# A change to a kernel

A Trainium2 kernel in raw Bass. Each change is traced through the code before it is run; then its result is given, and at the end why.

## The inputs

From the reference program:

~~~python
kernel_name = 'mk_adaln_d1_jaxref_r4_8c4886'
_drawn_inputs = setup_inputs
def setup_inputs(seed: int=0):
    np.random.seed(seed)
    _w = jnp.asarray
    def _L0_attn_setup():
        import jax, jax.numpy as jnp
        import numpy as np
        B, S, D = (4, 512, 256)
        key = jax.random.key(seed)
        k1, k2 = jax.random.split(key)
        x = jax.random.normal(k1, (B, S, D), dtype=jnp.float32)
        W = jax.random.normal(k2, (2 * D, D), dtype=jnp.float32) * 0.02
        return {'x': x, 'W': W}
    _L0_attn_in = _L0_attn_setup()
    def _L0_ffn_setup():
        import jax, jax.numpy as jnp
        import numpy as np
        H = 256
        I = 128
        E = 32
        TOP_K = 6
        N_GROUP = 8
        TOPK_GROUP = 4
        SCALE = 2.5
        N_SHARED = 2
        SI = I * N_SHARED
        B, S = (2, 256)
        key = jax.random.key(seed)
        ks = jax.random.split(key, 8)
        x = jax.random.normal(ks[0], (B, S, H), jnp.float32)
        gate_weight = jax.random.normal(ks[1], (E, H), jnp.float32) * 0.02
        e_score_correction_bias = jax.random.normal(ks[2], (E,), jnp.float32) * 0.01
        experts_gate_up = jax.random.normal(ks[3], (E, 2 * I, H), jnp.float32) * 0.02
        experts_down = jax.random.normal(ks[4], (E, H, I), jnp.float32) * 0.02
        shared_gate_w = jax.random.normal(ks[5], (SI, H), jnp.float32) * 0.02
        shared_up_w = jax.random.normal(ks[6], (SI, H), jnp.float32) * 0.02
        shared_down_w = jax.random.normal(ks[7], (H, SI), jnp.float32) * 0.02
        return {'x': x, 'gate_weight': gate_weight, 'e_score_correction_bias': e_score_correction_bias, 'experts_gate_up': experts_gate_up, 'experts_down': experts_down, 'shared_gate_w': shared_gate_w, 'shared_up_w': shared_up_w, 'shared_down_w': shared_down_w}
    _L0_ffn_in = _L0_ffn_setup()
    _L0_c = _w((lambda *s: np.random.randn(*s).astype(np.float32) * 0.05)(8, 256))
    _L0_wmod = _w((lambda *s: np.random.randn(*s).astype(np.float32) * 0.05)(256, 6 * 256) * 256 ** (-0.5))
    _d = {'L0_attn_x': _L0_attn_in['x'], 'L0_attn_W': _L0_attn_in['W'], 'L0_ffn_gate_weight': _L0_ffn_in['gate_weight'], 'L0_ffn_e_score_correction_bias': _L0_ffn_in['e_score_correction_bias'], 'L0_ffn_experts_gate_up': _L0_ffn_in['experts_gate_up'], 'L0_ffn_experts_down': _L0_ffn_in['experts_down'], 'L0_ffn_shared_gate_w': _L0_ffn_in['shared_gate_w'], 'L0_ffn_shared_up_w': _L0_ffn_in['shared_up_w'], 'L0_ffn_shared_down_w': _L0_ffn_in['shared_down_w'], 'L0_c': _L0_c, 'L0_wmod': _L0_wmod}
    _x0 = _d['L0_attn_x']
    _d['L0_attn_x'] = jax.random.normal(jax.random.fold_in(jax.random.key(seed), 1), (8, 512, 256), dtype=_x0.dtype)
    del _x0
    return _d
def setup_inputs(seed=0):
    import zlib
    import numpy as np
    out = dict(_drawn_inputs(seed))
    spreads = {}
    factors = {'L0_ffn_gate_weight': 8.0,
     'L0_ffn_e_score_correction_bias': 8.0,
     'L0_ffn_experts_gate_up': 8.0,
     'L0_ffn_experts_down': 8.0,
     'L0_ffn_shared_gate_w': 8.0,
     'L0_ffn_shared_up_w': 8.0,
     'L0_ffn_shared_down_w': 8.0}
    for name, (base, spread) in spreads.items():
        noise = np.random.default_rng([zlib.crc32(name.encode()), seed]).standard_normal(out[name].shape)
        drawn = base * np.exp(spread * noise) if base else spread * noise
        out[name] = jnp.asarray(drawn.astype(out[name].dtype))
    for name, factor in factors.items():
        out[name] = (out[name] * factor).astype(out[name].dtype)
    return out
~~~

## The kernel

This version passes the check below. Parts that the changes do not touch are left out, as marked.

~~~python
from contextlib import ExitStack
import concourse.bass as bass
from concourse import mybir
P = 128
ALU = mybir.AluOpType
ACT = mybir.ActivationFunctionType
AX = mybir.AxisListType
F32 = mybir.dt.float32
BF16 = mybir.dt.bfloat16
I32 = mybir.dt.int32
U32 = mybir.dt.uint32
I16 = mybir.dt.int16
LN_EPS = 1e-5
MIN_GATE = 0.25
MASKED = -1e30
NO_VALUE, CHOSEN = -3e38, -2e38
N_GROUP, TOPK_GROUP, TOP_K, ROUTE_SCALE = 8, 4, 6, 2.5
SA, CA, GA, SB, CB, GB = range(6)
# ... lines 19 to 25 stand in the diff
    E = gateT.shape[1]
    I = dnT.shape[1]
    SI = sdnT.shape[0]
    KD = D // P
    KI = SI // P
    NT = S // P
    T = B * S
    NM = 6 * D
    EG = E // N_GROUP
    CAP = T + P
    ROWS = E * CAP + P
    DEST, WEIGHT, ROW = D, D + E // 2, D + E // 2 + E
    BLOCKS = T * TOP_K // P + E
    NH = -(-BLOCKS // P)
# ... lines 40 to 46 stand in the diff
    FIRST_SUM = 16
    HALF_TURNS = NT // TILES
    SUMMED = (BLOCKS // XG - FIRST_SUM) // HALF_TURNS
    assert NH == 2 and E == PADS * (FULL // XG - PAD_TURN) and E == 1 << 5 and P == 1 << 7
    assert all(done_by(b) <= XG * (FIRST_SUM + HALF_TURNS * b - 2) for b in range(SUMMED))
    assert FIRST_SUM + HALF_TURNS * SUMMED == BLOCKS // XG and FULL < XG * FIRST_SUM
    with ExitStack() as ctx:
        def sb(name, shape, dt=F32):
            return ctx.enter_context(nc.sbuf_tensor(name, shape, dt))
        def sem(name):
            return ctx.enter_context(nc.semaphore(name))
        xs = sb("xs", [P, B * NT, D])
        gu_s = sb("gu_s", [P, KD, E, 2 * I])
        dn_s = sb("dn_s", [P, E, D])
        shared = sb("shared", [P, KD * 2 * SI + KI * D])
        sgu_s = shared[:, 0:KD * 2 * SI].rearrange("p (k n) -> p k n", k=KD)
        sdn_s = shared[:, KD * 2 * SI:].rearrange("p (k n) -> p k n", k=KI)
        gb_all = sb("gb_all", [P, B, D])
# ... lines 65 to 69 left out
        before = sb("before", [P, N_GROUP, N_GROUP])
# ... lines 71 to 86 left out
        probs = [early(S) for p in (0, 1)]
# ... lines 88 to 94 left out
        ga_all = sb("ga_all", [P, B, D])
        pad = sb("pad", [P, ROW])
        st = sb("st", [P, 2 * NT, 6])
        mv = sb("mv", [P, 2 * NT, 2])
        shift = sb("shift", [P, 2 * NT])
        modT = sb("modT", [P, 4, KD, B])
# ... lines 101 to 107 stand in the diff
        h2T = sb("h2T", [P, KD, S])
        negmax = sb("negmax", [P, NT])
# ... lines 110 to 116 stand in the diff
            "p (t g o) -> p t g o", t=NT, g=N_GROUP)
        by_experts = lambda at: routing[:, at:at + NT * E].rearrange("p (t e) -> p t e", t=NT)
        cgt, ceq = by_pairs(0), by_pairs(256)
        sfc, scores, weight, place_of, chosen_so_far = (by_experts(512 + NT * E * n) for n in range(5))
        gs = sb("gs", [P, NT, N_GROUP])
# ... lines 122 to 127 left out
        pos = [sb(f"pos{p}", [P, NT, TOP_K], I32) for p in (0, 1)]
        tsum = sb("tsum", [P, NT])
        ENTRIES = B * E
        count_i = routing[:, 0:ENTRIES + E].bitcast(I32).rearrange("p (b e) -> p b e", e=E)
        cum = routing[:, 0:ENTRIES]
        count = routing[:, 288:288 + ENTRIES + E].rearrange("p (b e) -> p b e", e=E)
        pick = routing[:, 288:288 + ENTRIES + 1]
        number = routing[:, 576:576 + ENTRIES]
        ahead = routing[:, 832:832 + ENTRIES]
        hit = ahead
        first = routing[:, 1088:1088 + ENTRIES + 1]
# ... lines 139 to 146 left out
        base_i = sb("base_i", [P, E], I32)
        expert_row = ga_all[0:1, 0, 0:NH * P].bitcast(I32)
        start_row = ga_all[0:1, 1, 0:NH * P].bitcast(I32)
        hT_row, KT_row = (buf[:].rearrange("p k s -> p (k s)") for buf in (hT, KT))
        values_row = V[:, 2:NT, :].rearrange("p t d -> p (t d)")
# ... lines 152 to 159 stand in the diff
        hs = [h2T[:, 0, P * (n + 2):P * (n + 3)] for n in (0, 1)]
        hsT = [h2T[:, 1, P * n:P * (n + 1)] for n in (0, 1)]
        dest = [sb(f"place{n}", [P, 1], I32) for n in range(XG)]
        wmod_s = gu_s[:, 0, 0:KD * NM // (2 * I), :].rearrange("p a n -> p (a n)").rearrange(
            "p (k n) -> p k n", k=KD)
        gate_dram = nc.dram_tensor("gate_dram", [2, B, D], F32)
        sorted_dram = nc.dram_tensor("sorted_dram", [ROWS, ROW], F32)
        y_dram = nc.dram_tensor("y_dram", [T * TOP_K, D], F32)
# ... lines 168 to 170 left out
        MODT = {SA: 0, CA: 1, SB: 2, CB: 3}
# ... lines 172 to 243 left out
        xg_loaded = [sem(f"xg_loaded{n}") for n in range(XG)]
# ... lines 245 to 248 left out
        hs_ready = sem("hs_ready")
        hs_turned = sem("hs_turned")
        hsT_ready = sem("hsT_ready")
        y_mm = sem("y_mm")
# ... lines 253 to 261 stand in the diff
        tile_gated = sem("tile_gated")
        rows_summed = sem("rows_summed")
        paired = sem("paired")
        summed = sem("summed")
        gated = sem("gated")
        out_ready = sem("out_ready")
        out_stored = sem("out_stored")
        waits_apart = sem("waits_apart")
        def apart(eng):
            eng.sem_inc(waits_apart, 1)
# ... lines 272 to 294 left out
        def run_blocks(eng, stages, skew, head, begin_turn=None, later=None, between=None, in_turn=None):
            deep = max(skew)
            nothing = lambda *at: None
            begin_turn, later, between, in_turn = (f or nothing for f in (begin_turn, later, between, in_turn))
            def one(r, q, k):
                for stage, s in zip(stages, skew):
                    if isinstance(r, int) and not 0 <= r - s < BLOCKS:
                        continue
                    stage(r - s, q + (k - s) // XG, (k - s) % XG, k - s)
            for q in range(head):
                begin_turn(q)
                for k in range(XG):
                    one(XG * q + k, q, k)
                    between(XG * q + k)
            with eng.Fori(head, FULL // XG) as q:
                begin_turn(q)
                for k in range(XG):
                    one(XG * q + k, q, k)
            later()
            with eng.Fori(FULL // XG, FIRST_SUM) as q:
                begin_turn(q)
                for k in range(XG):
                    one(XG * q + k, q, k)
            with eng.Fori(0, SUMMED) as b:
                for half in range(HALF_TURNS):
                    q = HALF_TURNS * b + (FIRST_SUM + half)
                    begin_turn(q)
                    for k in range(XG):
                        one(XG * q + k, q, k)
                        in_turn(b, half, k)
            if deep:
                begin_turn(BLOCKS // XG)
            for r in range(BLOCKS, BLOCKS + deep):
# ... lines 328 to 345 stand in the diff
            eng.dma_start(out.rearrange("b s d -> (b s) d")[bass.ds(n * P, P), :], tile_of(xs, 0, n)
                          ).then_inc(out_stored, 16)
        block = ctx.enter_context(nc.Block())
        @block.sync
        def _(sp):
# ... lines 351 to 353 left out
            for b in range(2):
                sp.dma_start(xs[:, NT * b:NT * (b + 1), :],
# ... lines 356 to 364 left out
            sp.dma_start(ga_all[:], gate_dram[0].partition_broadcast(P)).then_inc(ga_loaded, 16)
            for b in range(2, B):
                sp.dma_start(xs[:, NT * b:NT * (b + 1), :],
                             x[b].rearrange("(t p) d -> p t d", p=P)).then_inc(x_rest_loaded, 16)
            sp.dma_start(gb_all[:], gate_dram[1].partition_broadcast(P)).then_inc(gb_loaded, 16)
# ... lines 370 to 374 left out
            down_weights = lambda some: sp.dma_start(dn_s[:, some, :], dnT[some].rearrange("e p n -> p e n")
# ... lines 376 to 382 left out
            for p in (0, 1):
                sp.wait_ge(scattered[p], 16 * NT * TOP_K * (LEVELS // 2))
# ... lines 385 to 388 left out
            def first_rows_of_turn(q):
                _, regs = nc.values_load_multi_w_load_instructions(
                    start_row[0:1, bass.ds(q * XG, XG)], (mybir.EngineType.SP,), min_val=0, max_val=ROWS - P)
                first_row.update(enumerate(regs))
                if isinstance(q, int) and q < PAD_TURN:
                    return
                if pads_left:
                    sp.wait_ge(base_ready, 1)
                    _, last_rows = nc.values_load_multi_w_load_instructions(
                        base_i[0:1, bass.ds(PADS * (q - PAD_TURN), PADS)], (mybir.EngineType.SP,), min_val=0,
                        max_val=ROWS - P)
                    for row in last_rows:
                        sp.dma_start(sorted_dram[bass.ds(row, P), :], pad[:]).then_inc(padded, 16)
            def load_rows(i, q, n, at):
                if isinstance(i, int) and i == 6:
                    sp.wait_ge(attended, NT * B)
                if isinstance(i, int) and i == 7:
                    sp.wait_ge(share_hidden, KI * B)
                if not (isinstance(i, int) and i < XG):
                    sp.wait_ge(xg_turned, i - XG + 1)
                    apart(sp)
                    sp.wait_ge(hs_ready, i - XG + 1)
                    apart(sp)
                sp.dma_start(xg[n], sorted_dram[bass.ds(first_row[at], P), :]).then_inc(xg_loaded[n], 16)
            def last_rows_and_table():
                pads_left.clear()
                sp.wait_ge(padded, 16 * (E + 1))
                for p in (0, 1):
# ... lines 417 to 433 stand in the diff
                sp.dma_start(yt[k], outputs_of(LEFT + k)).then_inc(y_loaded[k], 16)
            sp.wait_ge(out_stored, 16 * B * NT)
        @block.gpsimd
        def _(pool):
# ... lines 438 to 448 left out
            g.iota(dest0[:], [[(P - 1) * TOP_K, NT]], base=0, channel_multiplier=TOP_K, **iota)
# ... lines 450 to 462 left out
            def scatter(b, p, tiles, columns=range(TOP_K)):
# ... lines 464 to 467 left out
                for t in tiles:
                    for j in columns:
                        g.indirect_dma_start(
                            out=sorted_dram[:, :], out_offset=bass.IndirectOffsetOnAxis(
                                ap=pos[p][:, t, j:j + 1].bitcast(U32), axis=0),
                            in_=rows[p][:, t, :], in_offset=None).then_inc(scattered[p], 16)
            def front(b, m, p):
                pass
            def attention(b, m, p, late, more):
                if not (isinstance(b, int) and b < 2):
                    scatter(b - 2, p, LATER)
                if late:
# ... lines 480 to 483 left out
            LAST_AT = {PIECES_AT + c * 5 // 2: c for c in range(NT * TOP_K)}
            assert max(LAST_AT) < FULL - 2 * XG
            def scatter_outputs(i, q, n, at):
# ... lines 487 to 490 left out
                g.indirect_dma_start(
                    out=y_dram[:, :], out_offset=bass.IndirectOffsetOnAxis(ap=dest[n][:, 0:1].bitcast(U32), axis=0),
                    in_=yb[n], in_offset=None, bounds_check=T * TOP_K - 1, oob_is_err=False
                    ).then_inc(y_scattered[n], 16)
                if isinstance(i, int) and i in LAST_AT:
                    c = LAST_AT[i]
                    scatter(B - 1, (B - 1) % 2, [c // TOP_K], [c % TOP_K])
            run_blocks(pool, [scatter_outputs], [0], FULL // XG - 1)
        @block.tensor
        def _(pe):
# ... lines 501 to 523 left out
            for j, n in enumerate((GA, GB)):
# ... lines 525 to 550 left out
            def back(source, bank_of, tiles):
                for t in tiles:
                    for k in range(KD):
                        at = D * (t % 2) + P * k
# ... lines 555 to 562 left out
            def share(b, c, to=2):
                if c == 0:
                    pe.wait_ge(V_ready, 2 * (b + 1) + 2 if not (isinstance(b, int) and b == B - 1) else 2 * B)
                elif to == 2:
                    pe.wait_ge(share_hidden, KI * b + c)
                for n in range(2):
                    for k in range(KD):
                        last = mm(bank[to + n][:], sgu_s[:, k, SI * n + P * c:SI * n + P * (c + 1)], h2T[:, k, :],
                                  start=(k == 0), stop=(k == KD - 1))
                last.then_inc(share_mm, 1)
# ... lines 573 to 576 left out
            def share_out(b):
                pe.wait_ge(share_hidden, KI * b + KI)
# ... lines 579 to 592 left out
            def turn_table(bank_of, columns):
                for c in columns:
                    for j, values in enumerate((table_e, table_r)):
                        at = P * (j * len(columns) + c - columns[0])
# ... lines 597 to 605 left out
            def attention(b, m, p, late, more):
# ... lines 607 to 644 left out
                if late:
                    pe.wait_ge(share_hidden, KI * b)
# ... lines 647 to 653 left out
                if late:
# ... lines 655 to 683 left out
            share(B - 1, 0)
            pe.wait_ge(o_scaled, NT * B)
            share(B - 1, 1, to=4)
# ... lines 687 to 691 left out
            expert_reg = [pe.alloc_register(f"expert{n}") for n in range(XG)]
            def load_expert(i, q, n, at):
                pe.reg_load(expert_reg[n], expert_row[0:1, bass.ds(i, 1)])
            def turn_rows(i, q, n, at):
# ... lines 696 to 700 left out
            def up(i, q, n, at):
                e = pe.snap(expert_reg[n], min_val=0, max_val=E - 1)
                pe.wait_ge(xgT_ready, i + 1)
                if isinstance(i, int) and i == 0:
                    pe.wait_ge(share_hidden, KI * (B - 1) + 1)
                for k in range(KD):
                    last = mm(bank[2 + n % 2][:, 0:2 * I], xgT[n % 2][:, P * k:P * (k + 1)],
                              gu_s[:, k, bass.ds(e, 1), :].rearrange("p a n -> p (a n)"), start=(k == 0),
                              stop=(k == KD - 1))
                last.then_inc(gu_mm, 1)
            def turn_hidden(i, q, n, at):
                pe.wait_ge(hs_ready, i + 1)
                if isinstance(i, int) and i == 0:
                    pe.wait_ge(share_hidden, KI * B)
                if not (isinstance(i, int) and i <= TABLE_TURNED):
                    pe.wait_ge(table_loaded, 2)
                nc.tensor.transpose(bank[4 + n % 2][:, 0:P], hs[n % 2], ident[:]).then_inc(hs_turned, 1)
                if isinstance(i, int) and i == TABLE_TURNED:
# ... lines 719 to 721 left out
            def down(i, q, n, at):
                e = pe.snap(expert_reg[n], min_val=0, max_val=E - 1)
# ... lines 724 to 727 left out
                if isinstance(i, int) and i == RANKS_AT:
                    rank_of(B - 1, rest[:, 0:NT * E], rest[:, NT * E:NT * E + E])
                if isinstance(i, int) and i == RANKS_AT + 2:
                    pe.wait_ge(rank_read, B)
                if isinstance(i, int) and 2 <= i - PIECES_AT < NT + 2:
                    pe.wait_ge(piece_gated, i - PIECES_AT - 1)
                if isinstance(i, int) and 0 <= i - PIECES_AT < NT:
# ... lines 735 to 741 stand in the diff
                for j in range(PE_ROWS):
                    last = mm(bank[k][:, 0:D], ident[:], y_row[k][j], start=(j == 0), stop=(j == PE_ROWS - 1))
                last.then_inc(rows_summed, 1)
            run_tiles(pe, [sum_rows])
        @block.scalar
        def _(act):
# ... lines 748 to 751 left out
            def normal(b, slot, ready):
                for t in range(NT):
                    a(normal_x[:, t, :], tile_of(xs, b, t), ACT.Identity, bias=shift[:, slot + t:slot + t + 1],
# ... lines 755 to 769 left out
            def return_h(b, p):
                if not (isinstance(b, int) and b < 2):
                    act.wait_ge(o_scaled, NT * (b - 1))
                for c, n in enumerate((6, 7)):
                    act.wait_ge(h_returned, 2 * b + c + 1)
                    copy(h[p][:, 2 * c:2 * c + 2, :].rearrange("p a d -> p (a d)"), bank[n][:]).then_inc(h_ready, 1)
            def return_rows(b, p, m):
                if not (isinstance(b, int) and b < 2):
                    act.wait_ge(scattered[p], 16 * NT * TOP_K * m)
                for c in range(2):
                    act.wait_ge(rows_returned, 2 * b + c + 1)
                    copy(rows[p][:, 2 * c:2 * c + 2, 0:D], bank[c][:].rearrange("p (a d) -> p a d", a=2)
                         ).then_inc(h2_ready, 1)
            def modulate(out, source, b, k, scale, offset):
                one = lambda n: modT[:, MODT[n], k, bass.ds(b, 1)]
                return a(out, source, ACT.Identity, bias=one(offset), scale=one(scale))
# ... lines 786 to 802 left out
            def share(b, c, to=2):
                if to != 2:
                    act.wait_ge(share_hidden, KI * b + c)
                act.wait_ge(share_mm, KI * b + c + 1)
                a(th[:], bank[to][:], ACT.Tanh, scale=0.5).then_inc(tanh_ready, 1)
            def attention(b, m, p, late, more):
# ... lines 809 to 822 left out
                if late:
                    share(b - 1, 0)
                copy_turned(0)
                exps(2)
                if late:
                    share(b - 1, 1)
# ... lines 829 to 852 left out
            share(B - 1, 0)
            share(B - 1, 1, to=4)
            def copy_rows(i, q, n, at):
# ... lines 856 to 859 left out
            def silu(i, q, n, at):
# ... lines 861 to 864 left out
            def copy_hidden(i, q, n, at):
# ... lines 866 to 869 left out
            def copy_out(i, q, n, at):
                act.wait_ge(y_mm, i + 1)
                if not (isinstance(i, int) and i < XG):
                    act.wait_ge(y_scattered[n], 16 * q)
                apart(act)
                copy(yb[n], bank[6 + n % 2][:, 0:D]).then_inc(y_ready, 1)
            def store_sums(b, half, k):
                if k == XG - 1:
                    for j in range(TILES):
# ... lines 879 to 885 stand in the diff
                store_tile(act, n)
            run_tiles(act, [store])
        @block.vector
        def _(dve):
# ... lines 890 to 892 left out
            link(v.tensor_scalar(sig_c[:], sig_c[:], 1.0, None, ALU.add))
            link(v.reciprocal(sig_c[:], sig_c[:]))
            v.tensor_tensor(silu_c[:], sig_c[:], cT_s[:], ALU.mult).then_inc(silu_c_steps, 1)
            dve.wait_ge(consts_ready, 1)
            STAT_STEPS = 5 + 3 * NEWTON
            def sums(b, tiles):
                for t in tiles:
                    last = v.bn_stats(st[:, t, :], tile_of(xs, b, t))
                return last
            def statistics(k, elements, tiles=range(NT)):
# ... lines 903 to 913 left out
                link(v.tensor_scalar(var, mv[:, 0:n, 1], LN_EPS, None, ALU.add))
                link(v.tensor_scalar(rs_i[:, 0:n], var.bitcast(I32), 1, None, ALU.logical_shift_right))
                link(v.tensor_scalar(y.bitcast(I32), rs_i[:, 0:n], -1.0, float(RSQRT_SEED), ALU.mult, ALU.add))
                for step in range(NEWTON):
                    link(v.tensor_tensor(rs_a[:, 0:n], y, y, ALU.mult))
                    link(v.scalar_tensor_tensor(out=rs_b[:, 0:n], in0=rs_a[:, 0:n], scalar=-0.5, in1=var,
                                                op0=ALU.mult, op1=ALU.mult))
                    link(v.scalar_tensor_tensor(out=y, in0=rs_b[:, 0:n], scalar=1.5, in1=y,
                                                op0=ALU.add, op1=ALU.mult))
                assert link.done[0] == STAT_STEPS, link.done
                v.scalar_tensor_tensor(out=shift[:, 0:n], in0=mv[:, 0:n, 0], scalar=-1.0, in1=y, op0=ALU.mult,
                                       op1=ALU.mult).then_inc(stats_ready, 1)
            def sum_ahead(b):
                for t in range(NT):
                    last = v.bn_stats(st[:, NT + t, :], tile_of(xs, b, t))
                last.then_inc(sums_ahead, 1)
            def turned_modulation(half):
                dve.wait_ge(modT_mm, half + 1)
                v.tensor_copy(modT[:, 2 * half], modT_bank[half][:, 0])
                v.tensor_scalar(modT[:, 2 * half + 1], modT_bank[half][:, 1], 1.0, None, ALU.add
                                ).then_inc(modT_ready, 1)
            def front(b, m, p):
# ... lines 936 to 938 left out
                link(v.tensor_scalar(sign, gate_bank[0:B, :], 0.0, 2.0, ALU.is_ge, ALU.mult))
                link(v.scalar_tensor_tensor(out=gates, in0=sign, scalar=1.0, in1=gate_bank[0:B, :], op0=ALU.subtract,
                                            op1=ALU.mult))
                link(v.tensor_scalar(gates, gates, MIN_GATE, None, ALU.max))
                v.scalar_tensor_tensor(out=gates, in0=sign, scalar=1.0, in1=gates, op0=ALU.subtract, op1=ALU.mult
                                       ).then_inc(gates_ready, 1)
            CHOOSE = 9
            def choose_groups(b, between=None):
                link = chain(dve, choose_steps, CHOOSE * b)
                dve.wait_ge(esig_ready, b + 1)
                link(v.tensor_scalar(esig[:], esig[:], 1.0, None, ALU.add))
                link(v.reciprocal(scores[:], esig[:]))
                link(v.tensor_tensor(sfc[:], scores[:], bias_s[:].to_broadcast([P, NT, E]), ALU.add))
                if between:
                    between()
                link(v.tensor_reduce(gs[:], sfc[:].rearrange("p t (g e) -> p t g e", e=EG), AX.X, ALU.max))
                pairs = [P, NT, N_GROUP, N_GROUP]
                other = gs[:].rearrange("p t (a o) -> p t a o", a=1).to_broadcast(pairs)
                this = gs[:].rearrange("p t (g a) -> p t g a", a=1).to_broadcast(pairs)
                v.tensor_tensor(cgt, other, this, ALU.is_gt)
                link(v.tensor_tensor(ceq, other, this, ALU.is_equal))
                link(v.tensor_tensor(ceq, ceq, before[:].rearrange("p (a g) o -> p a g o", a=1).to_broadcast(pairs),
                                     ALU.mult))
                link(v.tensor_tensor(cgt, cgt, ceq, ALU.add))
                link(v.tensor_reduce(rank[:], cgt, AX.X, ALU.add))
                link(v.tensor_scalar(rank[:], rank[:], float(TOPK_GROUP), None, ALU.is_lt))
                assert link.done[0] == CHOOSE, link.done
                v.tensor_tensor(masked[:, :, 0:E].rearrange("p t (g e) -> p t g e", e=EG),
                                sfc[:].rearrange("p t (g e) -> p t g e", e=EG),
                                rank[:].rearrange("p t (g a) -> p t g a", a=1)
                                .to_broadcast([P, NT, N_GROUP, EG]), ALU.mult).then_inc(sel_steps, 1)
            SELECT = 4
            def choose_experts(b, p):
                dve.wait_ge(sel_steps, SELECT * b + 1)
                apart(dve)
                for t in range(NT):
                    last = v.max(m8[:, t, :], masked[:, t, :])
                last.then_inc(sel_steps, 1)
                dve.wait_ge(sel_steps, SELECT * b + 2)
                v.memset(m8[:, :, TOP_K:8], NO_VALUE).then_inc(sel_steps, 1)
                dve.wait_ge(sel_steps, SELECT * b + 3)
                apart(dve)
                for t in range(NT):
                    last = v.match_replace(struck[:, t, :], m8[:, t, :], masked[:, t, :], CHOSEN)
                last.then_inc(sel_steps, 1)
                dve.wait_ge(sel_steps, SELECT * b + 4)
                v.tensor_scalar(sel[:], struck[:, :, 0:E], CHOSEN, None, ALU.is_equal).then_inc(sel_ready, 1)
# ... lines 986 to 992 left out
            def place(b, p):
# ... lines 994 to 1015 left out
                v.tensor_scalar(pos[p][:], p8[:, :, 0:TOP_K], -1.0, None, ALU.add).then_inc(pos_ready, 1)
            def share(b, c, to=2):
                dve.wait_ge(tanh_ready, KI * b + c + 1)
                if c == 0 and not (isinstance(b, int) and b == 0):
                    dve.wait_ge(share_added, b)
                    apart(dve)
                v.scalar_tensor_tensor(out=th[:], in0=th[:], scalar=1.0, in1=bank[to][:], op0=ALU.add, op1=ALU.mult
                                       ).then_inc(share_steps, 1)
                dve.wait_ge(share_steps, KI * b + c + 1)
                v.scalar_tensor_tensor(out=sh[:, c, :], in0=th[:], scalar=0.5, in1=bank[to + 1][:], op0=ALU.mult,
                                       op1=ALU.mult).then_inc(share_hidden, 1)
# ... lines 1027 to 1033 left out
            def add_share(b):
                dve.wait_ge(share_gated, b + 1)
                apart(dve)
                for c in range(NT // 2):
                    two = xs[:, bass.ds(NT * b + 2 * c, 2), :]
# ... lines 1039 to 1080 left out
            def write_column(piece, column):
# ... lines 1082 to 1086 left out
                table_link(v.scalar_tensor_tensor(out=table_e[:, column:column + 1], in0=level_f[:], scalar=-float(E),
                                                  in1=slot[:, 0:1], op0=ALU.mult, op1=ALU.add))
            def first_table():
# ... lines 1090 to 1099 left out
                dve.sem_inc(table_ready, 1)
            def take_table(turn, bank_of, columns, start, stop):
                dve.wait_ge(table_turned, turn)
                for j, row in enumerate((expert_row, start_row)):
                    at = P * j * len(columns)
                    last = v.tensor_copy(row[:, start:stop], bank_of[0:1, at:at + stop - start])
                last.then_inc(table_loaded, 1)
            def attention(b, m, p, late, more):
# ... lines 1108 to 1112 left out
                def output(i):
# ... lines 1114 to 1118 left out
                    v.scalar_tensor_tensor(out=t1, in0=attended_in(i)[:, 0:D], scalar=rinv[:, i:i + 1], in1=h[p][:, i, :],
                                           op0=ALU.mult, op1=ALU.add).then_inc(o_scaled, 1)
                    dve.wait_ge(o_scaled, NT * b + i + 1)
                    steps(v.tensor_tensor(t2[i % 2], t1, tile_of(ga_all, 0, b), ALU.mult))
                    v.tensor_tensor(tile_of(xs, b, i), tile_of(xs, b, i), t2[i % 2], ALU.add).then_inc(x2_ready, 1)
                if late:
                    choose_groups(b - 1)
                    share(b - 1, 0)
                    choose_experts(b - 1, 1 - p)
# ... lines 1128 to 1135 left out
                if late:
                    share(b - 1, 1)
                row_max(b, 3)
                output(1)
                if late:
# ... lines 1141 to 1159 left out
                if late:
# ... lines 1161 to 1163 left out
                if late:
# ... lines 1165 to 1170 left out
                if late:
# ... lines 1172 to 1174 left out
            for q in (0, 1):
                dve.wait_ge(x_loaded[q], 16)
                apart(dve)
            sum_ahead(1)
# ... lines 1179 to 1195 stand in the diff
                    dve.wait_ge(y_scattered[n], 16 * q)
                    apart(dve)
# ... lines 1198 to 1204 stand in the diff
                apart(dve)
                v.scalar_tensor_tensor(out=hs[n % 2], in0=sg[n % 2], scalar=xg[n][:, bass.ds(WEIGHT + e, 1)],
                                       in1=bank[2 + n % 2][:, I:2 * I], op0=ALU.mult, op1=ALU.mult).then_inc(hs_ready, 1)
            def gate_piece(t):
                dve.wait_ge(share_down, B + t)
                dve.wait_ge(y_ready, PIECES_AT + t + 1)
                dve.wait_ge(share_added, B - 1 + t)
                v.tensor_tensor(piece, bank[6 + (PIECES_AT + t) % 2][:, D:2 * D], gb_all[:, B - 1, :], ALU.mult
                                ).then_inc(piece_gated, 1)
                dve.wait_ge(piece_gated, t + 1)
                tile = xs[:, NT * (B - 1) + t, :]
                v.tensor_tensor(tile, tile, piece, ALU.add).then_inc(share_added, 1)
            def second_table(step):
                if step == 0:
                    count_rows(B, P - 1)
                elif step == 1:
                    count_blocks(B)
                elif step == 2:
                    table_link(v.tensor_tensor(count[:], count[:], per_level(in_first, B + 1), ALU.max))
                elif step == 3:
                    new_blocks(B)
                elif step == 4:
                    first_of(B)
                elif step == 5:
                    table_link(v.memset(first[:, ENTRIES:ENTRIES + 1], float(E * CAP)))
                    find_entry(ENTRIES, 0)
                elif step == 6:
                    find_row(ENTRIES + 1)
                elif step == 7:
                    write_column(0, 1)
                elif step == 8:
                    find_entry(ENTRIES, 1)
                elif step == 9:
                    find_row(ENTRIES + 1)
                elif step == 10:
# ... lines 1240 to 1310 stand in the diff
            def add_sum(n, k):
                dve.wait_ge(rows_summed, k + 1)
                dve.wait_ge(paired, k + 1)
                v.tensor_tensor(y_row[k][4], bank[k][:, 0:D], y_row[k][4], ALU.add).then_inc(summed, 1)
            def gate(n, k):
                dve.wait_ge(summed, k + 1)
                v.tensor_tensor(y_row[k][5], y_row[k][4], gb_all[:, n // NT, :], ALU.mult).then_inc(gated, 1)
            def add_x(n, k):
                dve.wait_ge(gated, k + 1)
                v.tensor_tensor(xs[:, n, :], xs[:, n, :], y_row[k][5], ALU.add).then_inc(out_ready, 1)
            run_tiles(dve, [pair, add_sum, gate, add_x])
# ... lines 1322 to 1342 left out
~~~

## The check

Each version is built for the chip and then run in the instruction-level simulator with its race detector on. The run must end, and the outputs must be finite and agree with the reference within bounds. A version can fail by a data race, a semaphore race, a deadlock, NaN or inf, wrong values, a read of memory that it has not written, or a refusal by the build. The simulator fills memory that was never written with NaN and refuses most reads of bytes that still belong to an earlier tile. The race detector takes semaphore waits and drains, with what follows from them, as order. Queue order serves between TensorE's matmuls and transposes, except in the row-tile case below; on another engine it does not order a compute instruction's write after an earlier compute instruction's read, whatever the distance. It also counts as data races, when nothing orders them, two engines on one PSUM bank and 32-partition quadrant, reads included; two matmuls from different row tiles of one tiling mode into one bank and quadrant; and two Pool instructions in which different Q7 cores both read or both write the same 16 partitions, the cores being counted from each operand's start partition. A wait on an engine's compute instruction covers its earlier compute instructions. Most reads of SBUF or PSUM bytes last written under another tensor's name are refused, padding included.

## Change 1, to the kernel above

~~~diff
--- before.py
+++ after.py
@@ -19,7 +19,6 @@
 RSQRT_SEED = 0x5F3759DF
 NEWTON = 3
 XG = 8
-YT = 8
 PE_ROWS = 4
 def build_adaln_block(nc, x, wT, gateT, bias, guT, dnT, sguT, sdnT, cT, wmod, out):
     B, S, D = x.shape
@@ -40,7 +39,7 @@
     LEVELS = B - 2
     FULL = (LEVELS * S * TOP_K - E * (P - 1)) // P // XG * XG - 4 * XG
     HEAD, PAD_TURN, PADS = 4, 2, 4
-    TABLE_AT, TABLE_TURNED = 13, 29
+    TABLE_AT, TABLE_TURNED = 13, 27
     RANKS_AT, PIECES_AT = 1, 5
     done_by = lambda b: max(FULL + E, (b + 1) * S * TOP_K // P + E)
     TILES = 2
@@ -101,7 +100,9 @@
         rs_v, rs_y, rs_a, rs_b = (sb(f"rs_{n}", [P, 2 * NT]) for n in "vyab")
         rs_i = sb("rs_i", [P, 2 * NT], I32)
         h = [sb(f"h{p}", [P, NT, D]) for p in (0, 1)]
-        rows = [sb(f"rows{p}", [P, NT, ROW]) for p in (0, 1)]
+        late = sb("late", [P, 2 * NT * ROW + KI * S])
+        rows = [late[:, NT * ROW * p:NT * ROW * (p + 1)].rearrange("p (t r) -> p t r", t=NT) for p in (0, 1)]
+        sh = late[:, 2 * NT * ROW:].rearrange("p (k s) -> p k s", k=KI)
         hT = sb("hT", [P, KD, S])
         KT = sb("KT", [P, KD, S])
         V = sb("V", [P, NT, D])
@@ -110,7 +111,6 @@
         rowsum = sb("rowsum", [P, NT])
         rinv = sb("rinv", [P, NT])
         th = sb("th", [P, S])
-        sh = sb("sh", [P, KI, S])
         esig = sb("esig", [P, NT, E])
         routing = sb("routing", [P, 1346])
         by_pairs = lambda at: routing[:, at:at + NT * N_GROUP * N_GROUP].rearrange(
@@ -152,8 +152,7 @@
         xg = [hT_row[:, ROW * n:ROW * (n + 1)] for n in range(3)] + [KT_row[:, ROW * n:ROW * (n + 1)] for n in range(3)] + \
              [values_row[:, 0:ROW], th[:, 0:ROW]]
         piece = h2T[:, 1, S - D:S]
-        row_bufs = [rows[0][:].rearrange("p t r -> p (t r)")[:, D * j:D * (j + 1)] for j in range(TILES)]
-        total = row_bufs
+        total = [routing[:, D * j:D * (j + 1)] for j in range(NT)]
         yb = [h[n // NT][:, n % NT, :] for n in range(XG)]
         xgT = [V[:, n, :] for n in (0, 1)]
         sg = [h2T[:, 0, P * n:P * (n + 1)] for n in (0, 1)]
@@ -253,9 +252,9 @@
         dest_ready = sem("dest_ready")
         y_ready = sem("y_ready")
         y_scattered = [sem(f"y_scattered{n}") for n in range(XG)]
-        y_loaded = [sem(f"y_loaded{k}") for k in range(YT)]
-        tile_loaded = [sem(f"tile_loaded{j}") for j in range(TILES)]
-        tile_free = [sem(f"tile_free{j}") for j in range(TILES)]
+        y_loaded = [sem(f"y_loaded{k}") for k in range(NT)]
+        tile_loaded = [sem(f"tile_loaded{j}") for j in range(NT)]
+        tile_free = [sem(f"tile_free{j}") for j in range(NT)]
         tile_halved = sem("tile_halved")
         tile_paired = sem("tile_paired")
         tile_summed = sem("tile_summed")
@@ -328,18 +327,21 @@
                 one(r, BLOCKS // XG, r - BLOCKS)
         def tile_of(buf, b, i):
             return buf[:, bass.ds(NT * b + i, 1), :].rearrange("p a d -> p (a d)")
+        YT = NT
         yt_place = gu_s[:].rearrange("p k e n -> p (k e n)")
         yt = [yt_place[:, TOP_K * D * k:TOP_K * D * (k + 1)] for k in range(YT)]
         y_row = [[t[:, D * j:D * (j + 1)] for j in range(TOP_K)] for t in yt]
-        LEFT = NT * SUMMED
-        assert B * NT - LEFT == YT
+        LEFT = NT * (SUMMED + 1)
+        assert SUMMED == B - 2 and YT == B * NT - LEFT
         def run_tiles(eng, stages):
             for k in range(YT + len(stages) - 1):
                 for s, stage in enumerate(stages):
                     if 0 <= k - s < YT:
                         stage(LEFT + k - s, k - s)
-        yt_early = [shared[:], ga_all[:, 2:8, :].rearrange("p b d -> p (b d)")]
-        assert TOP_K * D == KD * 2 * SI + KI * D and B >= 8
+        ROWS_OF = TOP_K * D
+        yt_early = [shared[:], ga_all[:, 2:8, :].rearrange("p b d -> p (b d)"), late[:, 0:ROWS_OF],
+                    late[:, ROWS_OF:2 * ROWS_OF]]
+        assert ROWS_OF == KD * 2 * SI + KI * D and B >= 8 and 2 * ROWS_OF <= 2 * NT * ROW + KI * S
         def outputs_of(n):
             return y_dram[bass.ds(n * (P * TOP_K), P * TOP_K), :].rearrange("(p j) d -> p (j d)", j=TOP_K)
         def store_tile(eng, n):
@@ -417,17 +419,21 @@
                     sp.wait_ge(scattered[p], 16 * NT * TOP_K * (B // 2))
                 sp.wait_ge(table_loaded, 2)
             def load_tile(b, half, k):
-                if k not in (3, 6):
+                if k != 1:
                     return
-                j = (3, 6).index(k)
-                if j == 0:
-                    for n in range(XG):
-                        sp.wait_ge(y_scattered[n], 16 * (HALF_TURNS * b + half + FIRST_SUM - 2))
-                        apart(sp)
-                sp.wait_ge(tile_free[j], HALF_TURNS * b + half + 1)
-                apart(sp)
-                sp.dma_start(yt_early[j], outputs_of(NT * b + TILES * half + j)).then_inc(tile_loaded[j], 16)
+                for n in range(XG):
+                    sp.wait_ge(y_scattered[n], 16 * (HALF_TURNS * b + half + FIRST_SUM - 2))
+                    apart(sp)
+                for j in range(TILES * half, TILES * (half + 1)):
+                    sp.wait_ge(tile_free[j], b + 1)
+                    apart(sp)
+                    sp.dma_start(yt_early[j], outputs_of(NT * b + j)).then_inc(tile_loaded[j], 16)
             run_blocks(sp, [load_rows], [0], PAD_TURN, first_rows_of_turn, last_rows_and_table, in_turn=load_tile)
+            for n in range(XG):
+                sp.wait_ge(y_scattered[n], 16 * (done_by(SUMMED) // XG))
+            for j in range(NT):
+                sp.wait_ge(tile_free[j], SUMMED + 1)
+                sp.dma_start(yt_early[j], outputs_of(NT * SUMMED + j)).then_inc(tile_loaded[j], 16)
             for n in range(XG):
                 sp.wait_ge(y_scattered[n], 16 * (BLOCKS // XG))
             for k in range(YT):
@@ -735,7 +741,7 @@
                     share_tile(i - PIECES_AT, rest).then_inc(share_down, 1)
                 mm(bank[6 + n % 2][:, 0:D], hsT[n % 2], dn_s[:, bass.ds(e, 1), :].rearrange("p a n -> p (a n)"),
                    start=True, stop=True).then_inc(y_mm, 1)
-            run_blocks(pe, [turn_rows, up, load_expert, turn_hidden, down], [0, 1, 0, 2, 3], HEAD,
+            run_blocks(pe, [turn_rows, turn_hidden, up, load_expert, down], [0, 3, 1, 0, 3], HEAD,
                        later=lambda: pe.wait_ge(table_loaded, 2))
             def sum_rows(n, k):
                 pe.wait_ge(y_loaded[k], 16)
@@ -879,7 +885,10 @@
                         act.wait_ge(out_ready, NT * b + (TILES * half + j + 1))
                         apart(act)
                         store_tile(act, NT * b + (TILES * half + j))
-            run_blocks(act, [copy_rows, silu, copy_hidden, copy_out], [0, 1, 2, 3], 1, in_turn=store_sums)
+            run_blocks(act, [copy_rows, silu, copy_hidden, copy_out], [0, 1, 3, 3], 1, in_turn=store_sums)
+            for j in range(NT):
+                act.wait_ge(out_ready, NT * SUMMED + j + 1)
+                store_tile(act, NT * SUMMED + j)
             def store(n, k):
                 act.wait_ge(out_ready, n + 1)
                 apart(act)
@@ -1179,17 +1188,21 @@
             statistics(0, [0, 1])
             turned_modulation(0)
             run_batches(dve, front, attention)
-            choose_groups(B - 1, lambda: share(B - 1, 0))
+            choose_groups(B - 1)
+            choose_experts(B - 1, (B - 1) % 2)
+            share(B - 1, 0)
             share(B - 1, 1, to=4)
-            choose_experts(B - 1, (B - 1) % 2)
             dve.wait_ge(table_loaded, 1)
-            for j in range(TILES):
+            for j in range(NT):
                 dve.sem_inc(tile_free[j], 1)
-            expert_reg = [dve.alloc_register(f"dve_expert{n}") for n in range(XG)]
-            def load_expert(i, q, n, at):
-                dve.reg_load(expert_reg[n], expert_row[0:1, bass.ds(i, 1)])
+            expert = {}
+            def experts_of_turn(q):
+                _, regs = nc.values_load_multi_w_load_instructions(
+                    expert_row[0:1, bass.ds(q * XG, XG)], (mybir.EngineType.DVE,), min_val=0, max_val=E - 1,
+                    skip_runtime_bounds_check_because="an entry's number modulo E")
+                expert.update(enumerate(regs))
             def read_dest(i, q, n, at):
-                e = dve.snap(expert_reg[n], min_val=0, max_val=E - 1)
+                e = dve.snap(expert[n], min_val=0, max_val=E - 1)
                 dve.wait_ge(xg_loaded[n], 16 * (q + 1))
                 apart(dve)
                 if not (isinstance(i, int) and i < XG):
@@ -1198,7 +1211,7 @@
                 v.tensor_scalar(dest[n][:], xg[n][:, DEST:WEIGHT].bitcast(I16)[:, bass.ds(e, 1)], -1.0, None, ALU.add
                                 ).then_inc(dest_ready, 1)
             def hidden(i, q, n, at):
-                e = dve.snap(expert_reg[n], min_val=0, max_val=E - 1)
+                e = dve.snap(expert[n], min_val=0, max_val=E - 1)
                 dve.wait_ge(silu_ready, i + 1)
                 if not (isinstance(i, int) and i < 2):
                     dve.wait_ge(hs_turned, i - 1)
@@ -1240,71 +1253,74 @@
                     write_column(1, 2)
                     dve.sem_inc(table_ready, 1)
             def last_batch(r):
-                if r == RANKS_AT + 3:
+                if r == RANKS_AT + 2:
                     rest = bank[6 + RANKS_AT % 2][:, D:2 * D]
                     dve.wait_ge(y_ready, RANKS_AT + 1)
                     read_ranks(B - 1, rest[:, 0:NT * E], rest[:, NT * E:NT * E + E])
                     dve.wait_ge(rank_read, B)
                     v.tensor_copy(base_i[:], hist[:, B, :]).then_inc(base_ready, 1)
-                elif r == RANKS_AT + 4:
+                elif r == RANKS_AT + 3:
                     place(B - 1, (B - 1) % 2)
-                elif 0 <= r - PIECES_AT - 4 < NT:
-                    gate_piece(r - PIECES_AT - 4)
+                elif 0 <= r - PIECES_AT - 3 < NT:
+                    gate_piece(r - PIECES_AT - 3)
                 elif r >= TABLE_AT:
                     second_table(r - TABLE_AT)
-                if r == TABLE_TURNED + 2:
+                if r == TABLE_TURNED + 1:
                     take_table(2, bank[4 + (TABLE_TURNED + 1) % 2], range(1, NH + 1), FULL, BLOCKS)
+            def halve(b, j):
+                dve.wait_ge(tile_loaded[j], 16 * (b + 1))
+                apart(dve)
+                some = TOP_K // 2 * D
+                v.tensor_tensor(yt_early[j][:, 0:some], yt_early[j][:, 0:some], yt_early[j][:, some:2 * some], ALU.add
+                                ).then_inc(tile_halved, 1)
+            def pair_up(b, j):
+                dve.wait_ge(tile_halved, NT * b + j + 1)
+                apart(dve)
+                v.tensor_tensor(yt_early[j][:, 0:D], yt_early[j][:, 0:D], yt_early[j][:, D:2 * D], ALU.add
+                                ).then_inc(tile_paired, 1)
+            def finish(b, j):
+                dve.wait_ge(tile_paired, NT * b + j + 1)
+                apart(dve)
+                v.tensor_tensor(total[j], yt_early[j][:, 0:D], yt_early[j][:, 2 * D:3 * D], ALU.add
+                                ).then_inc(tile_summed, 1)
+                dve.sem_inc(tile_free[j], 1)
+            def gate_tile(b, j):
+                dve.wait_ge(tile_summed, NT * b + j + 1)
+                apart(dve)
+                v.tensor_tensor(total[j], total[j], tile_of(gb_all, 0, b), ALU.mult).then_inc(tile_gated, 1)
+            def add_tile(b, j):
+                dve.wait_ge(tile_gated, NT * b + j + 1)
+                apart(dve)
+                tile = tile_of(xs, 0, NT * b + j)
+                v.tensor_tensor(tile, tile, total[j], ALU.add).then_inc(out_ready, 1)
             def sum_tiles(b, half, k):
-                def halve(j):
-                    dve.wait_ge(tile_loaded[j], 16 * (HALF_TURNS * b + half + 1))
-                    apart(dve)
-                    some = TOP_K // 2 * D
-                    v.tensor_tensor(yt_early[j][:, 0:some], yt_early[j][:, 0:some], yt_early[j][:, some:2 * some], ALU.add
-                                    ).then_inc(tile_halved, 1)
-                def pair(j):
-                    dve.wait_ge(tile_halved, NT * b + (TILES * half + j + 1))
-                    apart(dve)
-                    v.tensor_tensor(yt_early[j][:, 0:D], yt_early[j][:, 0:D], yt_early[j][:, D:2 * D], ALU.add
-                                    ).then_inc(tile_paired, 1)
-                def finish(j):
-                    dve.wait_ge(tile_paired, NT * b + (TILES * half + j + 1))
-                    apart(dve)
-                    v.tensor_tensor(total[j], yt_early[j][:, 0:D], yt_early[j][:, 2 * D:3 * D], ALU.add
-                                    ).then_inc(tile_summed, 1)
-                    dve.sem_inc(tile_free[j], 1)
-                def gate(j):
-                    dve.wait_ge(tile_summed, NT * b + (TILES * half + j + 1))
-                    apart(dve)
-                    v.tensor_tensor(total[j], total[j], tile_of(gb_all, 0, b), ALU.mult).then_inc(tile_gated, 1)
-                def add_x(j):
-                    dve.wait_ge(tile_gated, NT * b + (TILES * half + j + 1))
-                    apart(dve)
-                    tile = tile_of(xs, 0, NT * b + (TILES * half + j))
-                    v.tensor_tensor(tile, tile, total[j], ALU.add).then_inc(out_ready, 1)
+                one, two = TILES * half, TILES * half + 1
                 if k == 0:
-                    halve(0)
+                    halve(b, one)
                 elif k == 1:
-                    pair(0)
-                    finish(0)
+                    pair_up(b, one)
+                    finish(b, one)
                 elif k == 2:
-                    halve(1)
+                    halve(b, two)
                 elif k == 3:
-                    gate(0)
-                    pair(1)
+                    gate_tile(b, one)
+                    pair_up(b, two)
                 elif k == 4:
-                    add_x(0)
-                    finish(1)
+                    add_tile(b, one)
+                    finish(b, two)
                 elif k == 5:
-                    gate(1)
+                    gate_tile(b, two)
                 elif k == 6:
-                    add_x(1)
+                    add_tile(b, two)
             def second_table_there():
                 dve.wait_ge(table_loaded, 2)
                 dve.wait_ge(share_added, B - 1 + NT)
                 for p in (0, 1):
                     dve.wait_ge(scattered[p], 16 * NT * TOP_K * (B // 2))
-            run_blocks(dve, [load_expert, read_dest, hidden], [1, 1, 1], HEAD, later=second_table_there,
-                       between=last_batch, in_turn=sum_tiles)
+            run_blocks(dve, [read_dest, hidden], [0, 0], HEAD, experts_of_turn, second_table_there, last_batch, sum_tiles)
+            for step in (halve, pair_up, finish, gate_tile, add_tile):
+                for j in range(NT):
+                    step(SUMMED, j)
             def pair(n, k):
                 dve.wait_ge(y_loaded[k], 16)
                 v.tensor_tensor(y_row[k][4], y_row[k][4], y_row[k][5], ALU.add).then_inc(paired, 1)
~~~

### Trace

1. The hunks, in order.
 - `YT = 8` goes; `YT = NT` appears later. `TABLE_TURNED` goes from 29 to 27.
 - `late` holds both `rows` and `sh`. `total` moves to four 256-column parts of `routing`.
 - `y_loaded`, `tile_loaded` and `tile_free` become four each. `LEFT` covers `SUMMED + 1` batches. `yt_early` gains two parts of `late`.
 - SP loads two tiles at k == 1 and four after the loop. PE and ACT get new skews, and ACT stores four more tiles.
 - DVE chooses experts before the last shares, loads experts once per turn, and runs at skew 0. `last_batch` positions shift, the sum steps use four slots, and batch 6 is summed after the loop.

2. Constants: D=256, NT=4, B=8, E=32, ROW=304, BLOCKS=224, FULL=80, SUMMED=(28-16)//2=6. `LEFT`=28 and `YT`=4, so both asserts hold. `ROWS_OF`=1536=1024+512. `late` has 2432+1024=3456 columns, at least 3072. `total` ends at 1024 of 1346. Space: the merge adds nothing.

3. Does the PE order `[0, 3, 1, 0, 3]` keep buffers safe? At r=i+1 PE runs `turn_hidden(i-2)` and then `up(i)`. The first waits for hs_ready i-1, so `hidden(i-2)` has left bank 2+n%2. `silu(i)` follows `up(i)`, so `sg[n % 2]` is free too, although ACT's `copy_hidden` now comes a trip later. ACT's `copy_hidden(i)` at r=i+3 follows `copy_out(i-1)`, which waited for y_mm i, so `hsT[n % 2]` is free. `turn_hidden(i)` follows `down(i-1)`, which covers bank 4+n%2 given its usual hsT_ready wait. That line of `down` is left out.

4. Can skew 0 on DVE deadlock? `hidden(i)` needs silu(i), hence `up(i)` at PE r=i+1, and hs_turned i-1, hence `turn_hidden(i-2)` in the same PE trip, placed first. That needs `hidden(i-2)` and, for block 0 and past block 27, counts that DVE raises earlier. No cycle.

5. Ranks: DVE r=3 waits for y_ready 2, i.e. `copy_out(1)` at r=4. ACT's `silu(3)` there needs `up(3)` at PE r=4, ahead of `down(1)`. PE's `rank_read` wait is in `down(3)` at r=6. Pieces: DVE r=8+t needs `down(5+t)` at PE r=8+t; PE's first `piece_gated` wait is in `down(7)`, r=10. Both move forward.

6. Table: step 10 increments `table_ready` at DVE r=23. PE turns it in `turn_hidden(27)` at r=30, still in the 32-trip unrolled head. It uses bank 4+28%2=4, whose previous user, block 26, was copied before `down(26)` at r=29. DVE r=28 issues `hidden(28)`, which needs PE r=29 only, then takes from bank 4. PE r=31, `turn_hidden(28)`, waits for `table_loaded` 2. Closed.

7. DVE expert values: `experts_of_turn(q)` reads entries 8q to 8q+7 of the I32 row. Turns 0 to 9 use entries below 80; turns from 10 follow `later()`, which waits for `table_loaded` 2. With deep=0, no use crosses a turn. The builder's acceptance of the extra keyword and of a snap on the loaded value is not decided by printed lines.

8. Moved DVE chooser: `choose_experts` waits only on `sel_steps`, which DVE increments itself. ACT's `share(B - 1, 1, to=4)` waits for share_hidden 15, which comes afterwards. No earlier wait on it stands in `choose_groups`.

9. Who last uses `late` before the first tile load at turn 16? Pool's row scatters: SP waits for both `scattered` totals. PE's reads of `sh` in blocks 5 to 8 are covered through y_mm, y_ready and y_scattered at 16*14. `routing`: DVE's `table_loaded` 2 wait is on its own later copy and covers its earlier accesses.

10. Tile loop, b=0, turn 16: SP reaches k=1 after hs_ready 122, while DVE stands behind `hidden(128)` in `halve(0, 0)`. The load needs 14 scattered turns, 112 blocks; `done_by(0)`=112. Middle, b=3: 160 blocks against 128 needed. Last, b=5: 192 against 176. Half 1 loads slots 2 and 3, with tile_free b+1. ACT at k=7 waits for `add_tile` of k=6, behind `hidden(8q+6)`, whose silu ACT already issued. Closed.

11. After the loop SP waits for 25 scattered turns, 200 blocks, and `done_by(6)`=200. A partial count from two scatters is excluded: `copy_out` waits for the earlier scatter on slot n before the next is released. tile_free must be 7: one initial plus six finishes. tile_loaded reaches 112, as `halve(6, j)` asks. tile_summed goes on from 24 and out_ready reaches 28; the final tiles use 29 to 32, and out_stored sums 24+4+4=32.

12. Is the last reload of slots 2 and 3 safe behind `dve.sem_inc(tile_free[j], 1)`? It is a separate increment after `finish`, whose own completion goes to `tile_summed`. Inside the loop, a reload at turn q+2, k=1, also waits for hs_ready 8q+10, which covers `finish`. At the end, `finish(5, 2)` and `finish(5, 3)` run after blocks 217 and 220, while SP's last hs_ready wait is 216, so only `tile_free` remains. The Trainium skill's PSUM page warns that a sequencer increment can fire before the preceding engine instruction completes. The check, however, counts a wait on an engine's compute instruction as covering its earlier compute ones, and `sem_inc` is issued on DVE after `finish`. Whether that rule reaches a bare increment is the one open point.

13. `finish(b, j)` overwrites `total[j]` after waiting on `tile_paired`, a later DVE instruction than `add_tile(b-1, j)`, so that order holds. The final four use `gu_s` and banks 0 to 3 after all 28 scattered turns, hence after every `up` and its readers.

14. Weighing: waits, counts and buffer lifetimes agree at the head, middle and end. The riskiest access is the reload of `yt_early[2]` and `yt_early[3]` after turn 27, closed by `sp.wait_ge(tile_free[j], SUMMED + 1)` if the bare DVE increment carries its predecessors. The forecast is a pass, with a data race there as the main alternative.

Verdict before the run: it passes the check (chance of passing: 71 in 100).

### Result

The version failed with a data race.

~~~text
RaceCondition: Single-core race (core 0)
WRITE(late) without proper synchronization with prior op READ(late) which is DVE instruction #1387, but this WRITE is only synchronized with DVE instructions through #1386. The current op is SDMA packets on HWDGE queue of SP (qSPDynamicHW) engines 0,1,2,3,4,5,6,7,8,9,10,11,12,13,14,15 (#308 on engine 0).
Prior Instruction I-10657 : DVE TensorTensor out=[dt.float32@routing_set+512:[[1346, 128], [1, 256]]] in=[dt.float32@late_set:[[3456, 128], [1, 256]], dt.float32@late_set+512:[[3456, 128], [1, 256]]] op=AluOpType.add  update:S[tile_summed]++1
Current Instruction I-1210 :  SP DMACopy wait:S[tile_free2]>=7 out=[dt.float32@late_set:[[3456, 128], [1, 1536]]] in=[dt.float32@y_dram_set+5111808:[[1536, 128], [1, 1536]]] queue=qSPDynamicHW mode=Copy oob_is_err=True cce_op=AluOpType.bypass single_packet=False ant_dge_precooked=True  update:S[tile_loaded2]+=16
~~~

## Trying a fix

Step 12 located this fault: the prior READ is `finish(5, 2)`, DVE #1387, whose completion updates `tile_summed`. The reload of `late` at column 0 waits for `tile_free2` >= 7, a separate `sem_inc`, so it is ordered only through #1386. Slot 3 has the same gap.

~~~diff
--- before.py
+++ after.py
@@ -432,6 +432,6 @@
             for n in range(XG):
                 sp.wait_ge(y_scattered[n], 16 * (done_by(SUMMED) // XG))
+            sp.wait_ge(tile_summed, NT * SUMMED)
             for j in range(NT):
-                sp.wait_ge(tile_free[j], SUMMED + 1)
                 sp.dma_start(yt_early[j], outputs_of(NT * SUMMED + j)).then_inc(tile_loaded[j], 16)
             for n in range(XG):
~~~

`tile_summed` rises on completion of each `finish`, so 24 covers `finish(5, 2)` and `finish(5, 3)` before any of the four reloads. Both run inside the loop and need no post-loop load, so no cycle arises. Increment 25 needs `tile_loaded` 112, hence follows the wait. In-loop reloads remain covered by `hs_ready`. The remaining risk is a hidden fault in the last sums or stores, which looks small. Chance of passing: 87 in 100.

The patched version passed the check.

The run confirms that waiting for `tile_summed` 24 before the four reloads closes the race and hides no second fault; the patched version was not run on a chip. It cures the fault. Slots 0 to 2 now also wait for `finish(5, 3)`. A wait per slot on `NT * (SUMMED - 1) + j + 1`, inside the `for j` loop, is another place to mend.

## Why change 1 failed

The deciding rule is on the Trainium skill's PSUM page: a sequencer increment can fire before the preceding engine instruction completes, so it does not prove the read done. An increment on the completion of the reader, of a later DVE engine instruction or of a drain does.

On a chip the order is missing too. DMA start-up latency may hide it, so whether data would be damaged is unclear (not run).

The passing kernel had the same bare increments, but each early reload lay inside the loop, behind SP's later `hs_ready` waits.

The trace in hindsight. Step 12 found the exact place but left it open, although the page it cited settles it. It set the check's rule that a wait on an engine's compute instruction covers its earlier compute ones against that page. That rule would help only if a bare increment counted as an engine instruction's completion. The page says to attach the increment to the producing instruction, or to a drain. The code puts neither a drain nor a wait on `tile_summed` between `finish` and the bare increment.

Step 11's "one initial plus six finishes" is right as a count, but it counts increments issued, not reads completed. Step 14's claim that waits and buffer lifetimes agree at the end is false for slots 2 and 3. The step kept the point conditional and still forecast a pass, although it named a data race there as the main alternative.

The in-loop argument of step 12 holds: a reload at turn q+2 waits for `hs_ready` 8q+10, above the 8q+3 or 8q+6 that follows each `finish`. The patched version leaves those reloads as they were, and it passed.

To carry over. When a change moves a buffer reload out of a loop, check whether the "free" semaphore is raised by the last reader itself or by a bare `sem_inc` after it. If it is bare, find a completion wait that covers that reader for the final trip as well.
